# A change to a kernel

A Trainium2 kernel in Tile. Each change is traced through the code before it is run; then its result is given, and at the end why.

## The inputs

From the reference program:

~~~python
kernel_name = 'mk_seq_preln_d2_jaxref_r4_9938b0'
~~~

The reference program's inputs, by name, type and shape:

~~~text
L0_attn_x: float32 [4, 1024, 256]
L0_attn_W_qkv: float32 [256, 768]
L0_attn_W_out: float32 [256, 256]
L0_ffn_gate_w: float32 [256, 8]
L0_ffn_gate_b: float32 [8]
L0_ffn_rw1: float32 [8, 256, 512]
L0_ffn_rb1: float32 [8, 512]
L0_ffn_rw2: float32 [8, 256, 512]
L0_ffn_rb2: float32 [8, 512]
L0_ffn_rw3: float32 [8, 512, 256]
L0_ffn_rb3: float32 [8, 256]
L0_ffn_sw1: float32 [2, 256, 512]
L0_ffn_sb1: float32 [2, 512]
L0_ffn_sw2: float32 [2, 256, 512]
L0_ffn_sb2: float32 [2, 512]
L0_ffn_sw3: float32 [2, 512, 256]
L0_ffn_sb3: float32 [2, 256]
L1_attn_wq: float32 [256, 256]
L1_attn_bq: float32 [256]
L1_attn_wk: float32 [256, 256]
L1_attn_bk: float32 [256]
L1_attn_wv: float32 [256, 256]
L1_attn_bv: float32 [256]
L1_attn_wo: float32 [256, 256]
L1_attn_bo: float32 [256]
L1_attn_gamma: float32 [256]
L1_attn_beta: float32 [256]
L1_ffn_gate_w: float32 [256, 8]
L1_ffn_experts: float32 [8, 256, 256]
~~~

## The kernel

This version passes the check below. Parts that the changes do not touch are left out, as marked.

~~~python
from contextlib import ExitStack
import concourse.bass as bass
import concourse.tile as tile
from concourse import mybir
from concourse._compat import with_exitstack
from concourse.masks import make_identity
F32 = mybir.dt.float32
F32R = mybir.dt.float32r
BF16 = mybir.dt.bfloat16
I32 = mybir.dt.int32
U32 = mybir.dt.uint32
AF = mybir.ActivationFunctionType
ALU = mybir.AluOpType
AX = mybir.AxisListType
PSUM = bass.MemoryType.PSUM
P = 128
D = 256
NB = 4
S = 1024
NT = NB * S // P
UT = 4
UN = UT * P
NU = NT // UT
H = 16
DH = 16
WIN = 64
E = 8
FF = 512
NF = FF // P
CAP = S // E
RB_LOG = 8
RB = 1 << RB_LOG
RBLOCKS = 2 * NT * P // RB + E - 1
EPS = 1e-5
CLIP = 1e-6
NEG = -1e30
# ... lines 37 to 70 left out
):
    nc = tc.nc
    mm = nc.tensor.matmul
    const = ctx.enter_context(tc.tile_pool(name="const", bufs=1))
    small = ctx.enter_context(tc.tile_pool(name="small", bufs=3))
    env = {}
    def open_psum(stack, **tags):
        env["ps"] = {
            tag: (stack.enter_context(tc.tile_pool(name=f"ps_{tag}", bufs=bufs, space=PSUM, reuse_waits="tile")), banks)
            for tag, (banks, bufs) in tags.items()
        }
    def psum(tag):
        pool, banks = env["ps"][tag]
        return pool.tile([P, 512 * banks], F32, tag=tag, name=f"ps_{tag}")
    def two_banks():
        return psum("two")
    def y_bank():
        return psum("y")
    def one_bank():
        return psum("one")
# ... lines 91 to 93 left out
    for i in range(NT):
        xt = const.tile([P, D], F32, tag=f"x{i}", name=f"x{i}")
        nc.sync.dma_start(out=xt, in_=x_rows[i * P : (i + 1) * P, :])
        x_t.append(xt)
    ident = const.tile([P, P], F32, tag="ident", name="ident")
    make_identity(nc, ident)
    identb = const.tile([P, P], BF16, tag="identb", name="identb")
    make_identity(nc, identb)
    eps_t = const.tile([P, 1], F32, tag="eps", name="eps_t")
    nc.vector.memset(eps_t, EPS)
    Q_PARTS = (0, 0, 0, 1, 1, 2)
    K_PARTS = (0, 1, 2, 0, 1, 0)
    def inverse_root(dst, var):
        n = var.shape[1]
        def tiny(name, dtype=F32):
            return small.tile([P, n], dtype, tag=f"{name}{n}", name=name)
# ... lines 110 to 114 left out
        for k in range(3):
            nc.vector.tensor_tensor(t, y, half, ALU.mult)
            nc.vector.tensor_tensor(t, t, y, ALU.mult)
            nc.vector.scalar_tensor_tensor(dst if k == 2 else y, t, 1.5, y, ALU.add, ALU.mult)
    def statistics(tiles):
        n = len(tiles)
        mv = small.tile([P, n, 2], F32, tag="mvn", name="mvn")
        for j, t in enumerate(tiles):
            st = small.tile([P, 6], F32, tag="st", name="st")
            nc.vector.bn_stats(st, t)
            nc.vector.bn_aggr(mv[:, j, :], st)
        rstd = small.tile([P, n], F32, tag="rstdn", name="rstdn")
        inverse_root(rstd, mv[:, :, 1])
        return mv, rstd
    def transposed(tiles):
        tp = one_bank()
        for jj in range(2):
            for kc in range(2):
                nc.tensor.transpose(
                    tp[:, kc * D + jj * P : kc * D + (jj + 1) * P],
                    tiles[jj][:, kc * P : (kc + 1) * P],
                    ident,
                )
        return tp.rearrange("p (k t) -> p k t", k=2)
    def split_transposed(tiles, pool, bufs=None):
        n = len(tiles) * P
        xh = pool.tile([P, 2, n], F32R, tag="xh", name="xh", bufs=bufs)
        xl = pool.tile([P, 2, n], F32R, tag="xl", name="xl", bufs=bufs)
        for j2 in range(len(tiles) // 2):
            split_pair(xh, xl, j2, tiles)
        return xh, xl
    def split_pair(xh, xl, j2, tiles):
        src = transposed(tiles[2 * j2 : 2 * j2 + 2])
        hi = xh[:, :, j2 * D : (j2 + 1) * D]
        nc.scalar.copy(hi, src)
        nc.vector.tensor_tensor(xl[:, :, j2 * D : (j2 + 1) * D], src, hi.bitcast(F32), ALU.subtract)
    def mm3(dst, lhs, rhs, lcols, rcols, first=True, last=True):
        n = 0
        for kc in range(2):
            for a, b in ((0, 0), (0, 1), (1, 0)):
                mm(
                    dst,
                    lhsT=lhs[a][:, kc, lcols],
                    rhs=rhs[b][:, kc, rcols],
                    start=(first and n == 0),
                    stop=(last and n == 5),
                )
                n += 1
    def three_parts(dst, src, bias=None):
        left = env["p"].tile([P, 512], F32, tag="left3", name="left3", bufs=2)
        if bias is None:
            nc.scalar.copy(dst[:, 0], src)
            nc.vector.tensor_tensor(left, src, dst[:, 0], ALU.subtract)
        else:
            nc.scalar.activation(dst[:, 0], src, AF.Identity, bias=bias)
            nc.vector.scalar_tensor_tensor(left, src, bias, dst[:, 0], ALU.add, ALU.subtract)
        nc.scalar.copy(dst[:, 1], left)
        nc.gpsimd.tensor_tensor(dst[:, 2], left, dst[:, 1], ALU.subtract)
    def bf16_parts(dst, src):
        left = small.tile([P, src.shape[1]], F32, tag="left", name="left")[: src.shape[0]]
        nc.vector.tensor_copy(dst[:, 0], src)
        nc.vector.tensor_tensor(left, src, dst[:, 0], ALU.subtract)
        nc.vector.tensor_copy(dst[:, 1], left)
        nc.vector.tensor_tensor(dst[:, 2], left, dst[:, 1], ALU.subtract)
    def head_rows(pool, w, name):
        t = pool.tile([P, 2, D], F32, name=name)
        for r in range(4):
            nc.scalar.dma_start(
                out=t[32 * r : 32 * r + 32],
                in_=w.rearrange("(r g x) e -> r x g e", r=4, g=2)[r],
            )
        return t
    def scale_shift(dst, lo, hi):
        n = hi - lo
        mv = small.tile([P, n, 2], F32, tag=f"mv{n}", name="mv")
        for j in range(n):
            st = small.tile([P, 6], F32, tag="st", name="st")
            nc.vector.bn_stats(st, x_t[lo + j])
            nc.vector.bn_aggr(mv[:, j, :], st)
        inverse_root(dst[:, 0, lo:hi], mv[:, :, 1])
        nc.vector.scalar_tensor_tensor(
            dst[:, 1, lo:hi], mv[:, :, 0], -1.0, dst[:, 0, lo:hi], ALU.mult, ALU.mult
        )
    def normal(dst, i, st):
        nc.scalar.activation(
            dst, x_t[i], AF.Identity, bias=st[:, 1, i : i + 1], scale=st[:, 0, i : i + 1]
        )
    def normalised_context(oT):
        q = env["p"].tile([P, 2, 2, 2, 2, 32], F32, tag="oq", name="oq", bufs=2)
        nc.vector.transpose(q.rearrange("p a g s b c -> p (a g s b c)"), oT)
        rec = small.tile([P, 16, 1], F32, tag="recn", name="recn")
        flat = q.rearrange("p a g s b c -> p (a g s b) c")
        nc.vector.reciprocal(rec, flat[:, :, DH : DH + 1])
        o = env["p"].tile([P, 2, 2, 2, 2, DH], F32, tag="on", name="on", bufs=2)
# ... lines 209 to 216 left out
        cT = env["p"].tile([P, 2, P], F32, tag="cTn", name="cTn", bufs=2)
# ... lines 218 to 221 left out
    dram0 = ctx.enter_context(tc.tile_pool(name="d0", bufs=1, space=bass.MemoryType.DRAM))
    x_rout = dram0.tile([RBLOCKS * RB, D], F32, name="x_rout")
    y_rout = dram0.tile([RBLOCKS * RB, D], F32, name="y_rout")
    pick_row = const.tile([P, 2, NT], I32, tag="pick_row", name="pick_row")
    pick_gate = const.tile([P, 2, NT], F32, tag="pick_gate", name="pick_gate")
    stat_f = const.tile([P, 2, NT], F32, tag="stat_f", name="stat_f")
    lg = const.tile([P, NT, E], F32, tag="lg", name="lg")
    with ExitStack() as lc:
        wpool = lc.enter_context(tc.tile_pool(name="a0_w", bufs=1))
        pool = env["p"] = lc.enter_context(tc.tile_pool(name="a0", bufs=2))
        dram = lc.enter_context(tc.tile_pool(name="a0_d", bufs=2, space=bass.MemoryType.DRAM))
        open_psum(lc, two=(2, 2), one=(1, 4))
        VT = 2
        VN = VT * P
        NV = NT // VT
        w_hi = wpool.tile([P, 2, 3 * D], F32R, name="w_hi")
        w_lo = wpool.tile([P, 2, 3 * D], F32R, name="w_lo")
        for m in range(3):
            cols = slice(m * D, (m + 1) * D)
            raw = pool.tile([P, 2, D], F32, tag="xh", name="raw")
# ... lines 242 to 248 left out
        gw = wpool.tile([P, 2, E], F32, name="gw")
        nc.scalar.dma_start(out=gw, in_=gate0_w.rearrange("(k p) e -> p k e", p=P))
        gb = wpool.tile([P, 1, E], F32, name="gb")
        nc.gpsimd.dma_start(out=gb[:, 0], in_=gate0_b.partition_broadcast(P))
        mask_q, mask_k = [], []
        for first in range(2):
            mq = wpool.tile([P, 2, 192], BF16, name=f"mask_q{first}")
# ... lines 256 to 264 left out
            mk = wpool.tile([P, 8, WIN], BF16, name=f"mask_k{first}")
# ... lines 266 to 280 left out
        for n in range(4):
            q_st.append(wpool.tile([P, H, VN], BF16, name=f"q0_st{n}"))
            kt = wpool.tile([P, H, WIN + VN], BF16, name=f"k0_st{n}")
            nc.gpsimd.memset(kt[96:], -1.0)
            k_st.append(kt)
            vt = wpool.tile([P, 2 * VT, H, 32], F32, name=f"v0_st{n}")
            nc.gpsimd.memset(vt.rearrange("p w h c -> p (w h) c")[:, :, DH:], 1.0)
            v_st.append(vt)
        zeros = wpool.tile([P, 1, D], F32, name="zeros")
        nc.gpsimd.memset(zeros, 0.0)
        ZB = RBLOCKS * RB // P // 6
        stat0 = wpool.tile([P, 2, NT], F32, name="stat0")
        def clear_rows(n: int):
            nc.sync.dma_start(
                out=x_rout[n * ZB * P : (n + 1) * ZB * P].rearrange("(j p) d -> p j d", p=P),
                in_=zeros.to_broadcast([P, ZB, D]),
            )
        def begins(u: int) -> bool:
            return u % (S // VN) == 0
        def prepare(u: int):
            n = u % 4
            if u % 4 == 0:
                scale_shift(stat0, VT * u, VT * (u + 4))
                yield
            if begins(u):
                nc.gpsimd.memset(k_st[n][:96, :, :WIN], 0.0)
                nc.gpsimd.memset(v_st[n][:WIN, 0, :, :DH], 0.0)
            else:
                nc.gpsimd.tensor_scalar(
                    k_st[n][:96, :, :WIN], k_st[(u - 1) % 4][:96, :, VN:], 1.0, 0.0, ALU.mult, ALU.add
                )
            tiles = []
            for j in range(VT):
                xn = pool.tile([P, D], F32, tag="xnu", name="xnu", bufs=2 * VT)
                normal(xn, VT * u + j, stat0)
                tiles.append(xn)
            yield
            xh, xl = split_transposed(tiles, pool)
            yield
            pss, all_parts = [], []
            for m in range(2):
                ps = one_bank()
                for h2 in range(2):
                    lo = m * D + h2 * P
                    mm3(ps[:, h2 * VN : (h2 + 1) * VN], w0, (xh, xl), slice(lo, lo + P), slice(0, VN))
                pss.append(ps)
                yield
                parts = pool.tile([P, 3, 2, VN], BF16, tag="parts", name="parts")
                three_parts(parts.rearrange("p i h t -> p i (h t)"), ps)
                all_parts.append(parts)
            vt = v_st[n]
            ps = one_bank()
            for j in range(VT):
                mm3(ps[:, j * D : (j + 1) * D], (xh, xl), w0, slice(j * P, (j + 1) * P), slice(2 * D, 3 * D))
            yield
            for j in range(VT):
                nc.scalar.copy(
                    vt[:, 2 * j + 1, :, :DH],
                    ps[:, j * D : (j + 1) * D].rearrange("p (h d) -> p h d", h=H),
                )
            for m, parts_of in enumerate((Q_PARTS, K_PARTS)):
                scratch = dram.tile([3, D, VN], BF16, tag=f"qk{m}", name=f"qk{m}")
                nc.sync.dma_start(
                    out=scratch.rearrange("i (h p) t -> p (i h) t", h=2),
                    in_=all_parts[m].rearrange("p i h t -> p (i h) t"),
                )
                dst = q_st[n] if m == 0 else k_st[n][:, :, WIN:]
                for blk, i in enumerate(parts_of):
                    nc.sync.dma_start(
                        out=dst[DH * blk : DH * blk + DH],
                        in_=scratch[i].rearrange("(c d) t -> d c t", d=DH),
                    )
                yield
            for j in range(VT):
                if j > 0 or not begins(u):
                    src = vt[WIN:, 2 * j - 1] if j else v_st[(u - 1) % 4][WIN:, 2 * VT - 1]
                    nc.sync.dma_start(out=vt[:WIN, 2 * j], in_=src)
                nc.sync.dma_start(out=vt[WIN:, 2 * j], in_=vt[:WIN, 2 * j + 1])
        tops = {}
        def maxima(u: int, j: int, n: int):
            q, k = q_st[u % 4], k_st[u % 4]
            if n == 0:
                tops[u, j] = small.tile([P, H], F32, tag="tops", name="tops")
            sc = two_banks()
            for b in range(2):
                dst = sc[:, b * 512 : b * 512 + 384]
                for s in range(2):
                    h = 4 * n + 2 * b + s
                    mm(
                        dst[:, s * 192 : (s + 1) * 192],
                        lhsT=q[:96, h, j * P : (j + 1) * P],
                        rhs=k[:96, h, j * P : j * P + 192],
                        start=(s == 0), stop=False, skip_group_check=True,
                    )
                mm(
                    dst, lhsT=identb, rhs=mask_q[int(begins(u) and j == 0)],
                    start=False, stop=True, skip_group_check=True,
                )
            nc.vector.tensor_reduce(
                tops[u, j][:, 4 * n : 4 * n + 4],
                sc.rearrange("p (b c) -> p b c", b=2)[:, :, :384].rearrange("p b (s k) -> p b s k", s=2),
                AX.X,
                ALU.max,
            )
            if n == 3:
                streams.append(top_rows(u, j))
        def top_rows(u: int, j: int):
            q = q_st[u % 4]
            mp = small.tile([P, 3, H], BF16, tag="mp", name="mp")
            bf16_parts(mp, tops.pop((u, j)))
            yield
            ps = env["ps"]["one"][0].tile([3 * H, P], BF16, tag="one", name="mT_ps")
            nc.tensor.transpose(ps, mp.rearrange("p i h -> p (i h)"), identb)
            mT = small.tile([3 * H, P], BF16, tag="mT", name="mT")
            nc.scalar.copy(mT, ps)
            yield
            scratch = dram.tile([3, H, P], BF16, tag="m_d", name="m_d", bufs=4)
            nc.gpsimd.dma_start(out=scratch.rearrange("i h t -> (i h) t"), in_=mT)
            nc.gpsimd.dma_start(out=q[96:99, :, j * P : (j + 1) * P], in_=scratch)
        held = {}
        def weights(u: int, j: int, w: int):
# ... lines 402 to 404 left out
            for b in range(2):
                dst = sc[:, b * 512 : (b + 1) * 512]
                for s in range(8):
                    h = 8 * b + s
                    mm(
                        dst[:, s * WIN : (s + 1) * WIN],
                        lhsT=k[:99, h, t0 : t0 + P],
                        rhs=q[:99, h, t0 : t0 + WIN],
                        start=(s == 0), stop=False, skip_group_check=True,
                    )
                mm(
                    dst, lhsT=identb, rhs=mask_k[int(begins(u) and j == 0 and w == 0)],
                    start=False, stop=True, skip_group_check=True,
                )
            pt = pool.tile([P, H, WIN], F32, tag="pT", name="pT", bufs=3)
            nc.scalar.activation(pt.rearrange("p h q -> p (h q)"), sc, AF.Exp)
            return pt
        def sums(u: int, j: int, pts):
# ... lines 423 to 442 left out
            if j == VT - 1:
                streams.append(gate(u))
        def gate(u: int):
            i = u * VT
# ... lines 447 to 449 left out
            for j in range(VT):
                xn = pool.tile([P, D], F32, tag="xnu", name="xnu", bufs=2 * VT)
# ... lines 452 to 454 left out
            xT = pool.tile([P, 2, VN], F32, tag="left3", name="xT")
# ... lines 456 to 473 left out
            )
        streams = []
        def step():
            for s in list(streams):
                if next(s, streams) is streams:
                    streams.remove(s)
        for u in range(-3, NV):
            if u + 3 < NV:
                streams.append(prepare(u + 3))
            if 0 <= u < 6:
                clear_rows(u)
            for n in range(4 * VT):
                step()
                if 0 <= u + 1 < NV:
                    maxima(u + 1, n // 4, n % 4)
                if u >= 0 and n % 2 == 0:
                    j, w = n // 4, n // 2 % 2
                    if w == 0:
                        pts = []
                    pts.append(weights(u, j, w))
                if u >= 0 and n % 4 == 3:
                    streams.append(sums(u, n // 4, pts))
        while streams:
            step()
    with ExitStack() as lc:
        wpool = lc.enter_context(tc.tile_pool(name="f0_w", bufs=1))
        epool = lc.enter_context(tc.tile_pool(name="f0_e", bufs=2))
        pool = lc.enter_context(tc.tile_pool(name="f0", bufs=2))
        NE = E + 2
        open_psum(lc, two=(2, 2), one=(1, 2), y=(1, 2))
        def split(raw, hi, lo, engines=("vector", "vector"), scale=None):
            if scale is not None:
                nc.scalar.mul(raw, raw, scale)
            if engines[0] == "gpsimd":
                nc.gpsimd.tensor_scalar(hi, raw, 1.0, 0.0, ALU.mult, ALU.add)
            elif engines[0] == "scalar":
                nc.scalar.copy(hi, raw)
            else:
                nc.vector.tensor_copy(hi, raw)
            getattr(nc, engines[1]).tensor_tensor(lo, raw, hi.bitcast(F32), ALU.subtract)
        def load_expert(w1, w2, w3, engines, scale=None):
            parts = []
            for n, w in enumerate((w1, w2, w3)):
                shape = [P, 2, FF] if n < 2 else [P, NF, D]
                raw = epool.tile(shape, F32, tag=f"raw{n}", name="raw", bufs=1)
                nc.sync.dma_start(out=raw, in_=w)
                hi = epool.tile(shape, F32R, tag=f"hi{n}", name="hi")
                lo = epool.tile(shape, F32R, tag=f"lo{n}", name="lo")
                split(raw, hi, lo, engines[n], scale if n == 2 else None)
                parts.append((hi, lo))
            return parts
# ... lines 525 to 536 left out
        gp = gc.enter_context(tc.tile_pool(name="f0_g", bufs=1))
        b3_raw = gp.tile([3 * NE, D], F32, name="b3_raw")
# ... lines 539 to 541 left out
        b3 = wpool.tile([3 * NE, D], F32R, name="b3")
        b3_lo = gp.tile([3 * NE, D], F32, name="b3_lo")
# ... lines 544 to 547 left out
        bT = wpool.tile([P, NE, 2, NF], F32, name="bT")
        for n, (rb, sb) in enumerate(((rb1, sb1), (rb2, sb2))):
            b_raw = gp.tile([NE, FF], F32, tag="b_raw", name="b_raw")
# ... lines 551 to 561 left out
        bT_d = dram0.tile([E, P, 2 * NF], F32, name="bT_d")
# ... lines 563 to 566 left out
        def t3(name, dtype=F32):
            return gp.tile([P, NT, E], dtype, name=name)
        def t2(name):
            return gp.tile([P, NT, 1], F32, name=name)
        def wide(a):
            return a.to_broadcast([P, NT, E])
        down_i = wpool.tile([P, E], I32, name="down_i")
        nc.gpsimd.iota(down_i, pattern=[[-1, E]], base=E, channel_multiplier=0)
        down = wpool.tile([P, 1, E], F32, name="down")
        v.tensor_copy(down[:, 0, :], down_i)
        before = wpool.tile([P, P], BF16, name="before")
        nc.gpsimd.memset(before, 1.0)
        nc.gpsimd.affine_select(
            out=before, in_=before, compare_op=ALU.is_gt, fill=0.0,
            base=0, pattern=[[1, P]], channel_multiplier=-1,
        )
        ones_b = wpool.tile([P, P], BF16, name="ones_b")
        nc.gpsimd.memset(ones_b, 1.0)
        block_i = wpool.tile([P, RBLOCKS], I32, name="block_i")
        nc.gpsimd.iota(block_i, pattern=[[1, RBLOCKS]], base=0, channel_multiplier=0)
        block = wpool.tile([P, RBLOCKS, 1], F32, name="block")
# ... lines 588 to 619 left out
        flat_b = both_b.rearrange("p n e -> p (n e)")
        mm(ps[:, : NT * E], lhsT=before, rhs=flat_b, start=True, stop=True)
        mm(ps[:, NT * E :], lhsT=ones_b, rhs=flat_b, start=True, stop=True)
        row = t3("row")
# ... lines 624 to 627 left out
        a, b = total, lg
        step = 1
        while step < NT:
            v.tensor_copy(b[:, :step], a[:, :step])
            v.tensor_tensor(b[:, step:], a[:, step:], a[:, :-step], ALU.add)
            a, b = b, a
            step *= 2
        v.tensor_tensor(row, row, a, ALU.add)
        blocks_i = gp.tile([P, 1, E], I32, name="blocks_i")
        cnt = gp.tile([P, 1, E], F32, name="cnt")
# ... lines 638 to 640 left out
        ends = [gp.tile([P, 1, E], F32, name=f"ends{n}") for n in range(2)]
        v.tensor_copy(ends[0], blocks_i)
        first = gp.tile([P, 1, E], F32, name="first")
        v.tensor_scalar(first, ends[0], -1.0, None, ALU.mult)
        a, b = ends
        step = 1
        while step < E:
            v.tensor_copy(b[:, :, :step], a[:, :, :step])
            v.tensor_tensor(b[:, :, step:], a[:, :, step:], a[:, :, :-step], ALU.add)
            a, b = b, a
            step *= 2
        v.tensor_tensor(first, first, a, ALU.add)
        first_row = gp.tile([P, 1, E], F32, name="first_row")
        v.tensor_scalar(first_row, first, float(RB), None, ALU.mult)
        v.tensor_tensor(row, row, first_row.to_broadcast([P, NT, E]), ALU.add)
        rows_f = gp.tile([P, 2, NT], F32, name="rows_f")
# ... lines 657 to 662 left out
        cmp = gp.tile([P, RBLOCKS, E], F32, name="cmp")
# ... lines 664 to 669 left out
        of_f = gp.tile([P, RBLOCKS], F32, name="of_f")
        v.tensor_reduce(of_f, cmp, AX.X, ALU.add)
        v.tensor_scalar(of_f, of_f, -1.0, None, ALU.add)
        block_of = wpool.tile([P, RBLOCKS], I32, name="block_of")
        v.tensor_copy(block_of, of_f)
        share = gp.tile([P, NT, NE], F32, name="share")
        nc.gpsimd.memset(share, 0.5)
        v.tensor_tensor(share[:, :, :E], both, pr, ALU.mult)
        sh = wpool.tile([P, NT, 3 * NE], F32R, name="sh")
# ... lines 679 to 682 left out
        spool = lc.enter_context(tc.tile_pool(name="f0_s", bufs=2))
        def hidden(w, x, bias, f, n, hi_engine):
            ps = two_banks()
            for m in range(2):
                mm3(ps[:, m * n : (m + 1) * n], w[m], x, slice(f * P, (f + 1) * P), slice(0, n))
            act = spool.tile([P, n], F32, tag="act", name="act")
            nc.scalar.activation(act, ps[:, :n], AF.Silu, bias=bias[:, 0, f : f + 1])
            glu = spool.tile([P, n], F32, tag="glu", name="glu")
            v.scalar_tensor_tensor(glu, ps[:, n : 2 * n], bias[:, 1, f : f + 1], act, ALU.add, ALU.mult)
            gh = spool.tile([P, n], F32R, tag=f"gh{n}", name="gh", bufs=3 * UN // n)
            gl = spool.tile([P, n], F32R, tag=f"gl{n}", name="gl", bufs=3 * UN // n)
            split(glu, gh, gl, (hi_engine, "vector"))
            return gh, gl
        no_rows = wpool.tile([1, 512], BF16, name="no_rows")
        nc.gpsimd.memset(no_rows, 0.0)
        def half(banks, j):
            return banks[j // 2][:, (j % 2) * D : (j % 2 + 1) * D]
        def outward(dst, g, w3, f, j, first, last):
            for t, (a, b) in enumerate(((0, 0), (0, 1), (1, 0))):
                mm(
                    dst,
                    lhsT=g[a][:, j * P : (j + 1) * P],
                    rhs=w3[b][:, f],
                    start=(first and t == 0),
                    stop=(last and t == 2),
                    skip_group_check=True,
                )
        chunks = [(e, f) for e in range(2) for f in range(NF)]
        for u in range(NU):
            tiles = []
            for j in range(UT):
                i = u * UT + j
                xn = spool.tile([P, D], F32, tag="xn", name="xn", bufs=2 * UT)
# ... lines 716 to 726 left out
            for n in chunks + [None]:
# ... lines 728 to 731 left out
                if waiting is not None:
                    if ys is None:
                        ys = [y_bank() for _ in range(2)]
                        for ps in ys:
                            mm(ps, lhsT=no_rows[:, :P], rhs=no_rows, start=True, stop=False, skip_group_check=True)
                    we, wf, wg = waiting
                    for j in range(UT):
                        outward(half(ys, j), wg, shared[we][2], wf, j, False, False)
                waiting = g
            tp = one_bank()
# ... lines 742 to 745 left out
            shT = spool.tile([3 * NE, UN], F32R, tag="shT", name="shT")
            nc.scalar.copy(shT, tp[: 3 * NE])
            for j in range(UT):
                mm(
                    half(ys, j),
                    lhsT=shT[:, j * P : (j + 1) * P],
                    rhs=b3,
                    start=False,
                    stop=True,
                    skip_group_check=True,
# ... lines 756 to 759 left out
        def ready(j: int):
            e = nc.sync.value_load(block_of[0:1, j : j + 1], min_val=0, max_val=E - 1)
            one = bass.ds(e, 1)
            xr = pool.tile([P, RB // P, D], F32, tag="xr", name="xr")
# ... lines 764 to 766 left out
            bias = pool.tile([P, 2, NF], F32, tag="bias", name="bias")
# ... lines 768 to 778 left out
        def finish(j: int, w, gs):
            ps = y_bank()
            for k in range(RB // P):
                for f in range(NF):
                    outward(half([ps], k), gs[f], w[2], f, k, f == 0, f == NF - 1)
            y = spool.tile([P, RB // P, D], F32, tag="glu", name="y")
            nc.scalar.copy(y.rearrange("p k d -> p (k d)"), ps)
            nc.sync.dma_start(
                out=y_rout[j * RB : (j + 1) * RB].rearrange("(k p) d -> p k d", p=P), in_=y
            )
        now, waiting = ready(0), None
        for j in range(RBLOCKS):
            w, x2, bias = now
            gs = []
            for f in range(NF):
                gs.append(hidden(w, x2, bias, f, RB, "scalar"))
                if f == 0 and waiting is not None:
                    finish(*waiting)
                if f == 0 and j + 1 < RBLOCKS:
                    now = ready(j + 1)
            waiting = (j, w, gs)
        finish(*waiting)
    def gathered(i: int):
        ygs = []
        for k in range(2):
            yg = env["p"].tile([P, D], F32, tag="xnu", name="yg", bufs=UT)
            nc.gpsimd.indirect_dma_start(
                out=yg[:, :],
                out_offset=None,
                in_=y_rout[:, :],
                in_offset=bass.IndirectOffsetOnAxis(ap=pick_row[:, k, i : i + 1], axis=0),
            )
            ygs.append(yg)
        return ygs
    def combine(i: int, ygs):
        for k in range(2):
            nc.vector.scalar_tensor_tensor(
                x_t[i], ygs[k], pick_gate[:, k, i : i + 1], x_t[i], ALU.mult, ALU.add
            )
    f1 = ctx.enter_context(tc.tile_pool(name="f1", bufs=1))
    f1_d = ctx.enter_context(tc.tile_pool(name="f1_d", bufs=1, space=bass.MemoryType.DRAM))
    BE = NB * E
    TB = S // P
    xn_d = [f1_d.tile([S, D], F32, name=f"xn_d{b}") for b in range(NB)]
    y_d = [f1_d.tile([E * CAP, D], F32, name=f"y_d{b}") for b in range(NB)]
    gw1 = f1.tile([P, 2, E], F32, name="gw1")
    nc.sync.dma_start(out=gw1, in_=gate1_w.rearrange("(k p) e -> p k e", p=P))
    ones = f1.tile([P, P], F32, name="ones")
    nc.gpsimd.memset(ones, 1.0)
    stat3, gates = stat_f, lg
    slot_gate = f1.tile([P, BE], F32, name="slot_gate")
    slot_tok = f1.tile([P, BE], F32, name="slot_tok")
    slot_row = f1.tile([P, BE], I32, name="slot_row")
    streams = []
    def step():
        env["step"] += 1
        for s in list(streams):
            if next(s, streams) is streams:
                streams.remove(s)
    def steps(n: int):
        for _ in range(n):
            yield
    def turn(n=3, rank=1):
        env["tickets"] += 1
        ticket = (rank, env["tickets"])
        env["queue"].append(ticket)
        while env["step"] < env["free"] or min(env["queue"]) != ticket:
            yield
        env["queue"].remove(ticket)
        env["free"] = env["step"] + n
    def gates_of(u: int):
        i = u * UT
        yield from steps(env["lag"] // 2)
        scale_shift(stat3, i, i + UT)
        yield from steps(env["lag"])
        for j2 in range(UT // 2):
            tiles = []
            for j in (2 * j2, 2 * j2 + 1):
                xn = env["p"].tile([P, D], F32, tag="y", name="xn3", bufs=UT + 1)
                normal(xn, i + j, stat3)
                t = (i + j) % TB
                nc.sync.dma_start(out=xn_d[(i + j) // TB][t * P : (t + 1) * P], in_=xn)
                tiles.append(xn)
            yield
            yield from turn(2, 2)
            xT = env["p"].tile([P, 2, D], F32, tag="left3", name="xT3")
            nc.scalar.copy(xT, transposed(tiles))
            yield
            yield from turn(2, 2)
            ps = one_bank()
            for jj in range(2):
                for kc in range(2):
                    mm(
                        ps[:, jj * E : (jj + 1) * E],
                        lhsT=xT[:, kc, jj * P : (jj + 1) * P],
                        rhs=gw1[:, kc],
                        start=(kc == 0),
                        stop=(kc == 1),
                    )
            yield
            nc.vector.tensor_scalar(
                gates[:, i + 2 * j2 : i + 2 * j2 + 2],
                ps[:, : 2 * E].rearrange("p (j e) -> p j e", j=2),
                CLIP,
                None,
                ALU.max,
            )
        env["gated"] = u
    def choose(b0: int, b1: int):
        nb = b1 - b0
# ... lines 889 to 891 left out
        for _ in range(8):
            part = small.tile([P, nb, E], F32, tag=f"part{nb}", name="part")
# ... lines 894 to 899 left out
            rc = small.tile([P, nb, 1, E], F32, tag=f"rc{nb}", name="rc")
            nc.vector.reciprocal(rc[:, :, 0], ps[:, :n].rearrange("p (b e) -> p b e", b=nb))
            nc.vector.tensor_tensor(by_seq, by_seq, rc.to_broadcast([P, nb, TB, E]), ALU.mult)
            rsum = small.tile([P, nb * TB, 1], F32, tag=f"rsum{nb}", name="rsum")
# ... lines 904 to 906 left out
            nc.vector.tensor_tensor(g, g, rsum.to_broadcast([P, nb * TB, E]), ALU.mult)
        while not env["roomy"]:
            yield
        by_tile = env["p"].tile([P, TB, n], F32, tag="left3", name="by_tile")
# ... lines 911 to 914 left out
        w = env["p"].tile([P, E, 2, D], F32, tag="raw1", name="w_e", bufs=1)
        nc.sync.dma_start(out=w, in_=experts.rearrange("e (k p) f -> p e k f", p=P))
        space = env["p"].tile([n, 3, S], F32, tag="raw0", name="space", bufs=1)
# ... lines 918 to 945 left out
        slots = slice(b0 * E, b1 * E)
# ... lines 947 to 950 left out
        for e in range(E):
            for b in range(b0, b1):
                while env["open"] >= env["most_open"]:
                    yield
                env["open"] += 1
                streams.append(expert(b, e, w[:, e]))
                yield
    def expert(b: int, e: int, w):
        n = b * E + e
        xg = env["p"].tile([P, D], F32, tag="xnu", name="xg", bufs=UT)
# ... lines 961 to 972 left out
        xgT = env["p"].tile([P, 2, P], F32, tag=("xh", "xl")[env["turned"] % 2], name="xgT", bufs=env["vx"])
        env["turned"] += 1
        nc.scalar.copy(xgT.rearrange("p k t -> p (k t)"), ps[:, :D])
        yield
        yield from turn(2, 2)
        ps = one_bank()
        for kc in range(2):
            mm(ps[:, :D], lhsT=xgT[:, kc], rhs=w[:, kc], start=(kc == 0), stop=(kc == 1))
        yield
        yg = env["p"].tile([P, D], F32, tag="vx", name="yg", bufs=env["vx"])
        nc.scalar.activation(yg, ps[:, :D], AF.Copy, scale=slot_gate[:, n : n + 1])
        nc.sync.dma_start(out=y_d[b][e * CAP : (e + 1) * CAP, :], in_=yg)
        env["open"] -= 1
    with ExitStack() as lc:
        wpool = lc.enter_context(tc.tile_pool(name="a1_w", bufs=1))
        pool = env["p"] = lc.enter_context(tc.tile_pool(name="a1", bufs=2))
        dram = lc.enter_context(tc.tile_pool(name="a1_d", bufs=2, space=bass.MemoryType.DRAM))
        HN = S // H
        open_psum(lc, two=(2, 2), w=(1, 2), one=(1, 1), o=(1, 1))
        UH = UN // HN
        GH = 4
        NG = NT * P // HN // GH
        wqkv = []
        for n, (w, f) in enumerate(((wq, DH**-0.5), (wk, None), (wv, None))):
            raw = pool.tile([P, 2, D], F32, tag=("xh", "xl")[n % 2], name="raw", bufs=1)
            nc.sync.dma_start(out=raw, in_=w.rearrange("(k p) e -> p k e", p=P))
            hi = wpool.tile([P, 2, D], F32R, name=f"w1_hi{n}")
            lo = wpool.tile([P, 2, D], F32R, name=f"w1_lo{n}")
            if f is not None:
                nc.scalar.mul(raw, raw, f)
            nc.vector.tensor_copy(hi, raw)
            nc.vector.tensor_tensor(lo, raw, hi.bitcast(F32), ALU.subtract)
            wqkv.append((hi, lo))
        wo_t = head_rows(wpool, wo, "wo1")
        b_cols = []
        for n, b in enumerate((bq, bk)):
            t = wpool.tile([P, 2], F32, name=f"b1_{n}")
            with nc.allow_non_contiguous_dma(reason="256 values once"):
                nc.sync.dma_start(out=t, in_=b.rearrange("(k p) -> p k", p=P))
            b_cols.append(t)
        nc.vector.tensor_scalar(b_cols[0], b_cols[0], DH**-0.5, None, ALU.mult)
        rows_b = []
        for n, a in enumerate((gamma, beta, bo)):
            t = wpool.tile([P, D], F32, name=f"rows_b{n}")
            nc.gpsimd.dma_start(out=t, in_=a.partition_broadcast(P))
            rows_b.append(t)
        gamma_b, beta_b, bo_b = rows_b
        bv_f = wpool.tile([3, D], F32, name="bv_f")
        nc.gpsimd.dma_start(out=bv_f, in_=bv.partition_broadcast(3))
        bv_p = wpool.tile([3, 3, D], BF16, name="bv_p")
        bf16_parts(bv_p, bv_f)
        bv3 = wpool.tile([3, D], BF16, name="bv3")
        for i in range(3):
            nc.sync.dma_start(out=bv3[i : i + 1], in_=bv_p[i : i + 1, i])
        ones3 = wpool.tile([3, P], BF16, name="ones3")
        nc.gpsimd.memset(ones3, 1.0)
        q_st, k_st, v_st = [], [], []
        for n in range(3):
            q_st.append(wpool.tile([P, GH, H, HN], BF16, name=f"q_st{n}"))
            kt = wpool.tile([P, GH, H, HN], BF16, name=f"k_st{n}")
            nc.gpsimd.memset(kt[96:], -1.0)
            k_st.append(kt)
            vt = wpool.tile([P, 2, GH // 2, 8, 32], F32, name=f"v_st{n}")
            nc.gpsimd.memset(vt.rearrange("p a j k c -> p (a j k) c")[:, :, DH:], 1.0)
            v_st.append(vt)
        stat1 = wpool.tile([P, 2, NT], F32, name="stat1")
        def fetch(u: int):
            for i in range(u * UT, (u + 1) * UT):
                ygs = gathered(i)
                yield from steps(5)
                combine(i, ygs)
                yield
        def prepare(u: int):
            begun, lead = env["step"], 32 if u else 0
            scale_shift(stat1, u * UT, (u + 1) * UT)
            yield from steps(12 if u else 1)
            tiles = []
            for j in range(UT):
                xn = pool.tile([P, D], F32, tag="xnu", name="xnu", bufs=UT)
                normal(xn, u * UT + j, stat1)
                tiles.append(xn)
            yield
            xh = pool.tile([P, 2, UN], F32R, tag="xh", name="xh", bufs=1)
            xl = pool.tile([P, 2, UN], F32R, tag="xl", name="xl", bufs=1)
            for j2 in range(UT // 2):
                yield from turn()
                split_pair(xh, xl, j2, tiles)
            raws = []
            for n, parts_of in enumerate((Q_PARTS, K_PARTS)):
                scratch = dram.tile([3, D, UN], BF16, tag=f"qk{n}", name=f"qk{n}")
                parts = pool.tile([P, 3, 2, UN], BF16, tag="parts", name="parts", bufs=1)
                for h2 in range(2):
                    yield from turn()
                    ps = one_bank()
                    mm3(ps, wqkv[n], (xh, xl), slice(h2 * P, (h2 + 1) * P), slice(0, UN))
                    yield
                    three_parts(parts[:, :, h2], ps, b_cols[n][:, h2 : h2 + 1])
                    yield
                nc.sync.dma_start(
                    out=scratch.rearrange("i (h p) t -> p (i h) t", h=2),
                    in_=parts.rearrange("p i h t -> p (i h) t"),
                )
                raw = pool.tile([96, H, UN], BF16, tag=f"raw{n}", name=f"raw{n}", bufs=1)
                for blk, i in enumerate(parts_of):
                    nc.sync.dma_start(
                        out=raw[DH * blk : DH * blk + DH],
                        in_=scratch[i].rearrange("(c d) t -> d c t", d=DH),
                    )
                raws.append(raw)
            for g in (2 * u, 2 * u + 1):
                while env["step"] < begun + (lead + GH * 8 + 4 if g % 2 else lead + 5):
                    yield
                vt = v_st[g % 3]
                vx = pool.tile([P, 2, 8, DH], F32, tag="vx", name="vx", bufs=1)
                yield from turn()
                ps = one_bank()
                for j in range(2):
                    t = 2 * (g % 2) + j
                    dst = ps[:, j * D : (j + 1) * D]
                    mm3(dst, (xh, xl), wqkv[2], slice(t * P, (t + 1) * P), slice(0, D), last=False)
                    mm(dst, lhsT=ones3, rhs=bv3, start=False, stop=True)
                yield
                src = ps.rearrange("p (j k c d) -> p j k c d", j=2, c=2, d=DH)
                for a in range(2):
                    rows = slice(64 * a, 64 * a + 64)
                    nc.scalar.copy(vt[rows, a, :, :, :DH], src[rows, :, :, a])
                    nc.scalar.copy(vx[rows], src[rows, :, :, 1 - a])
                yield
                for a in range(2):
                    nc.sync.dma_start(
                        out=vt[64 - 64 * a : 128 - 64 * a, a, :, :, :DH].rearrange(
                            "p j k d -> p (j k) d"
                        ),
                        in_=vx[64 * a : 64 * a + 64].rearrange("p j k d -> p (j k) d"),
                    )
                for hh in range(GH):
                    h = (g % 2) * GH + hh
                    for n, st in enumerate((q_st, k_st)):
                        dst, src = st[g % 3][:96, hh], raws[n][:, :, h * HN : (h + 1) * HN]
                        if n == 0:
                            nc.vector.tensor_copy(dst, src)
                        else:
                            nc.gpsimd.tensor_scalar(dst, src, 1.0, 0.0, ALU.mult, ALU.add)
                    yield
            env["roomy"] = u == NU - 1
        tops = {}
        def maxima(g: int, hh: int, qt: int):
            q, k_ = q_st[g % 3][:, hh], k_st[g % 3][:, hh]
            if (hh % 2, qt) == (0, 0):
                tops[g] = small.tile([P, 2, 8], F32, tag="tops", name="tops")
            sc = two_banks()
            for kk in range(2):
                mm(
                    sc[:, kk * 512 : (kk + 1) * 512],
                    lhsT=q[:96, 2 * qt : 2 * qt + 2].rearrange("p c t -> p (c t)"),
                    rhs=k_[:96, 8 * kk : 8 * kk + 8].rearrange("p c t -> p (c t)"),
                    start=True,
                    stop=True,
                )
            nc.vector.tensor_reduce(tops[g][:, hh % 2, qt : qt + 1], sc, AX.X, ALU.max)
            if (hh % 2, qt) == (1, 7):
                streams.append(top_rows(g, hh - 1, tops.pop(g)))
        def top_rows(g: int, hh: int, top):
            mp = small.tile([P, 3, 16], BF16, tag="mp", name="mp")
            bf16_parts(mp, top.rearrange("p h q -> p (h q)"))
            yield
            yield from turn(2, 0)
            ps = env["ps"]["one"][0].tile([48, P], BF16, tag="one", name="mT_ps")
            nc.tensor.transpose(ps, mp.rearrange("p i n -> p (i n)"), identb)
            yield
            mT = small.tile([48, P], BF16, tag="mT", name="mT")
            nc.scalar.copy(mT, ps)
            yield
            scratch = dram.tile([3, 2, H, HN], BF16, tag="m_d", name="m_d", bufs=4)
            nc.gpsimd.dma_start(out=scratch.rearrange("i h (q c) t -> (i h q) (c t)", c=2), in_=mT)
            nc.gpsimd.dma_start(
                out=q_st[g % 3][96:99, hh : hh + 2].rearrange("p h c t -> p (h c t)"),
                in_=scratch.rearrange("i h c t -> i (h c t)"),
            )
        def weights(g: int, hh: int, k: int):
            q, k_ = q_st[g % 3][:, hh], k_st[g % 3][:, hh]
            pt = pool.tile([P, 1024], F32, tag="pT", name="pT", bufs=4)
            for qq in range(2):
                sc = psum("w")
                mm(
                    sc,
                    lhsT=k_[:99, 2 * k : 2 * k + 2].rearrange("p c t -> p (c t)"),
                    rhs=q[:99, 8 * qq : 8 * qq + 8].rearrange("p c t -> p (c t)"),
                    start=True,
                    stop=True,
                )
                nc.scalar.activation(pt[:, qq * 512 : (qq + 1) * 512], sc, AF.Exp)
            return pt
        held = {}
        def sums(g: int, hh: int, k: int, pt):
            if (hh % 2, k) == (0, 0):
                held["oT"] = psum("o")
            for r in range(4):
                mm(
                    held["oT"][32 * r : 32 * r + 32, (hh % 2) * D : (hh % 2 + 1) * D],
                    lhsT=v_st[g % 3][:, hh % 2, hh // 2, k],
                    rhs=pt[:, r * D : (r + 1) * D],
                    start=(k == 0),
                    stop=(k == 7),
                )
            if (hh % 2, k) == (1, 7):
                streams.append(output(g * GH // 2 + hh // 2, held.pop("oT")))
        def output(i: int, oT):
            oT_s = pool.tile([P, 512], F32, tag="left3", name="oT_s")
            nc.scalar.copy(oT_s, oT)
            yield
            y = pool.tile([P, D], F32, tag="y", name="y", bufs=UT + 1)
            normal(y, i, stat1)
            cT = normalised_context(oT_s)
            nc.gpsimd.tensor_tensor(y, y, bo_b, ALU.add)
            yield
            yield from turn(2)
            y_ps = one_bank()
            for gp in range(2):
                mm(y_ps[:, :D], lhsT=cT[:, gp], rhs=wo_t[:, gp], start=(gp == 0), stop=(gp == 1))
            yield
            nc.vector.tensor_tensor(y, y, y_ps[:, :D], ALU.add)
            yield
            ys = held.setdefault("ys", [])
            ys.append(y)
            if len(ys) < UT:
                return
            del held["ys"]
            mv, rstd = statistics(ys)
            yield
            add = nc.vector if i == NT - 1 else nc.gpsimd
            for j in range(UT):
                nc.vector.tensor_scalar(
                    ys[j], ys[j], mv[:, j, 0:1], rstd[:, j : j + 1], ALU.subtract, ALU.mult
                )
                add.tensor_tensor(ys[j], ys[j], gamma_b, ALU.mult)
                add.tensor_tensor(ys[j], ys[j], beta_b, ALU.add)
                xt = x_t[i - UT + 1 + j]
                add.tensor_tensor(xt, xt, ys[j], ALU.add)
                yield
            env["lag"] = 12 if i < NT - 1 else 1
            streams.append(gates_of(i // UT))
        env.update(step=0, free=0, tickets=0, turned=0, queue=[], open=0, most_open=2, gated=-1, roomy=False, vx=1)
        waiting, chosen = [], []
        UB = NU // NB
        for _ in fetch(0):
            pass
        for g in range(-2, NG):
            for n in range(GH * 8):
                u = g // 2 + 2
                if g == -2 and n == 0:
                    streams.append(prepare(0))
                if g % 2 == 0 and n == 6 and u < NU:
                    streams.append(fetch(u))
                if g % 2 and n == 0 and u < NU:
                    streams.append(prepare(u))
                step()
                if 0 <= g + 1 < NG:
                    maxima(g + 1, n // 8, n % 8)
                if g >= 0:
                    waiting.append((g, n // 8, n % 8, weights(g, n // 8, n % 8)))
                    if len(waiting) > (3 if waiting[0][1] % 2 == 0 and waiting[0][2] < 1 else 2):
                        sums(*waiting.pop(0))
                    if len(waiting) > 2 and waiting[0][2] > 0:
                        sums(*waiting.pop(0))
                if env["gated"] == NU - UB - 1 and not chosen:
                    chosen.append(choose(0, NB - 1))
                    streams.append(chosen[0])
        for w in waiting:
            sums(*w)
        while env["gated"] < NU - 1 or len(streams) > 0:
            step()
    with ExitStack() as lc:
        wpool = lc.enter_context(tc.tile_pool(name="f1_w", bufs=1))
        pool = env["p"] = lc.enter_context(tc.tile_pool(name="f1_p", bufs=2))
        open_psum(lc, two=(2, 2), one=(1, 4))
        env.update(vx=4, most_open=4)
        place_i = wpool.tile([P, S], I32, name="place_i")
        nc.gpsimd.iota(place_i, pattern=[[1, S]], base=0, channel_multiplier=0)
        place = wpool.tile([P, S], F32, name="place")
        nc.vector.tensor_copy(place, place_i)
        slot_i = wpool.tile([P, BE], I32, name="slot_i")
        nc.gpsimd.iota(slot_i, pattern=[[0, BE]], base=1, channel_multiplier=1)
        slot_col = wpool.tile([P, BE, BE], BF16, name="slot_col")
        nc.gpsimd.memset(slot_col, 0.0)
        nc.vector.tensor_copy(
            slot_col.rearrange("p n m -> p (n m)")[:, :: BE + 1], slot_i
        )
        number_i = wpool.tile([P, E], I32, name="number_i")
        nc.gpsimd.iota(number_i, pattern=[[1, E]], base=0, channel_multiplier=0)
        number = wpool.tile([P, 1, E], F32, name="number")
        nc.vector.tensor_copy(number[:, 0, :], number_i)
        first_slot = wpool.tile([P, 1, E], F32, name="first_slot")
        nc.vector.tensor_scalar(first_slot, number, float(CAP), -1.0, ALU.mult, ALU.add)
        def collect(b0: int, b1: int):
            nb = b1 - b0
            n0, nn = b0 * E, nb * E
            rank_ps = two_banks()
            for n in range(nn):
                hot = pool.tile([P, S], BF16, tag="hot", name="hot", bufs=3)
                nc.vector.tensor_scalar(hot, place, slot_tok[:, n0 + n : n0 + n + 1], None, ALU.is_equal)
                for hf in range(2):
                    mm(
                        rank_ps[:nn, hf * 512 : (hf + 1) * 512],
                        lhsT=slot_col[:, n, :nn],
                        rhs=hot[:, hf * 512 : (hf + 1) * 512],
                        start=(n == 0),
                        stop=(n == nn - 1),
                    )
                yield
            rankT = wpool.tile([nn, S], F32, name=f"rankT{b0}")
            nc.scalar.copy(rankT, rank_ps[:nn, :])
            yield
            ps = one_bank()
            for t in range(TB):
                nc.tensor.transpose(
                    ps[:, t * nn : (t + 1) * nn], rankT[:, t * P : (t + 1) * P], ident[:nn, :nn]
                )
            TBB = TB * nb
            def t3(name):
                return wpool.tile([P, TBB, E], F32, name=f"{name}{b0}")
            rank = t3("rank")
            nc.scalar.copy(rank.rearrange("p n e -> p (n e)"), ps[:, : TBB * E])
            yield
            key = t3("key")
            nc.vector.tensor_scalar(key, rank, float(E), None, ALU.mult)
            nc.vector.tensor_tensor(key, key, number.to_broadcast([P, TBB, E]), ALU.add)
            best = wpool.tile([P, TBB, 1], F32, name=f"best{b0}")
# ... lines 1301 to 1304 left out
            taken = wpool.tile([P, TBB], F32, name=f"taken{b0}")
            nc.vector.tensor_scalar(taken, best[:, :, 0], E - 0.5, None, ALU.is_gt)
            src_f = wpool.tile([P, TBB], F32, name=f"src_f{b0}")
            nc.vector.tensor_reduce(src_f, key, AX.X, ALU.add)
            nc.vector.tensor_tensor(src_f, src_f, taken, ALU.mult)
            src_row = wpool.tile([P, TBB], I32, name=f"src_row{b0}")
            nc.vector.tensor_copy(src_row, src_f)
            yield
            for b in range(b0, b1):
                for t in range(TB):
                    i, n = b * TB + t, t * nb + b - b0
                    yr = pool.tile([P, D], F32, tag="yr", name="yr", bufs=6)
# ... lines 1317 to 1328 left out
        rest = collect(0, NB - 1)
        streams.append(last)
        streams.append(rest)
        while streams:
            step()
        for _ in collect(NB - 1, NB):
            pass
_INS = [
    "L0_attn_x", "L0_attn_W_qkv", "L0_attn_W_out",
# ... lines 1338 to 1344 left out
_OUTS = [((NB, S, D), "float32")]
def kernel(**inputs):
# ... lines 1347 to 1350 left out
    from concourse.bass_utils import run_bass_kernel_spmd as _run
    nc = _bacc.Bacc("TRN2", target_bir_lowering=False, num_devices=1)
    arrays, args = {}, []
    for name in _INS:
        a = _np.ascontiguousarray(inputs[name])
        arrays[f"in_{name}_dram"] = a
        args.append(nc.dram_tensor(f"in_{name}_dram", a.shape, _mybir.dt.from_np(a.dtype), kind="ExternalInput").ap())
    for i, (shape, dtype) in enumerate(_OUTS):
        dt = _mybir.dt.from_np(_np.dtype(dtype))
        args.append(nc.dram_tensor(f"out_{i}_dram", shape, dt, kind="ExternalOutput").ap())
# ... lines 1361 to 1366 left out
~~~

## The check

Each version is built for the chip and then run in the instruction-level simulator with its race detector on. The run must end, and the outputs must be finite and agree with the reference within bounds. A version can fail by a data race, a semaphore race, a deadlock, NaN or inf, wrong values, a read of memory that it has not written, or a refusal by the build. The simulator fills memory that was never written with NaN and refuses most reads of bytes that still belong to an earlier tile. Tile gives a tile its slot at its first write; tiles of one tag take their slots in the order in which the code first writes them, while other ready work may be reordered; a deadlock over slots is found when the kernel is built. The race detector takes semaphore waits and drains, with what follows from them, as order. Queue order serves between TensorE's matmuls and transposes, except in the row-tile case below; on another engine it does not order a compute instruction's write after an earlier compute instruction's read, whatever the distance. It also counts as data races, when nothing orders them, two engines on one PSUM bank and 32-partition quadrant, reads included; two matmuls from different row tiles of one tiling mode into one bank and quadrant; and two Pool instructions in which different Q7 cores both read or both write the same 16 partitions, the cores being counted from each operand's start partition. A wait on an engine's compute instruction covers its earlier compute instructions. Most reads of SBUF or PSUM bytes last written under another tensor's name are refused, padding included.

## Change 1, to the kernel above

~~~diff
--- before.py
+++ after.py
@@ -1043,7 +1043,7 @@
                 combine(i, ygs)
                 yield
         def prepare(u: int):
-            begun, lead = env["step"], 32 if u else 0
+            begun, lead = env["step"], LEAD if u else 0
             scale_shift(stat1, u * UT, (u + 1) * UT)
             yield from steps(12 if u else 1)
             tiles = []
@@ -1215,17 +1215,17 @@
         env.update(step=0, free=0, tickets=0, turned=0, queue=[], open=0, most_open=2, gated=-1, roomy=False, vx=1)
         waiting, chosen = [], []
         UB = NU // NB
-        for _ in fetch(0):
-            pass
+        LEAD = 44
+        for u in range(2):
+            for _ in fetch(u):
+                pass
+        streams.append(prepare(0))
         for g in range(-2, NG):
             for n in range(GH * 8):
-                u = g // 2 + 2
-                if g == -2 and n == 0:
-                    streams.append(prepare(0))
-                if g % 2 == 0 and n == 6 and u < NU:
-                    streams.append(fetch(u))
-                if g % 2 and n == 0 and u < NU:
-                    streams.append(prepare(u))
+                for stream, before in ((fetch, LEAD + 26), (prepare, LEAD)):
+                    u, off = divmod(n + g * GH * 8 + before, 2 * GH * 8)
+                    if off == 0 and 0 < u + 1 < NU:
+                        streams.append(stream(u + 1))
                 step()
                 if 0 <= g + 1 < NG:
                     maxima(g + 1, n // 8, n % 8)
~~~

### Trace

1. Hunks in order.
 - In `prepare`, the constant 32 in `lead` becomes `LEAD`. This sets when the v part reads `xh`, `xl`, and when `vx`, `v_st`, `q_st` and `k_st` are written.
 - Before the loop, `LEAD = 44` is set, `fetch(0)` and `fetch(1)` are drained in full, and `prepare(0)` is appended. This touches `x_t`, tag "xnu" and the gathers from `y_rout`.
 - In the loop, three conditions become one `divmod` rule for starting `fetch` and `prepare`. It sets the code order of tags "xnu", "xh", "xl", "parts", "raw0", "raw1", "vx" and PSUM tag "one".

2. Names. `LEAD` is a local of the kernel function, read by the closure `prepare` only when the generator first runs. `prepare(0)` is appended after `LEAD = 44`, and its body starts in `step()`. Is it unbound at any read? No: the assignment comes before every `next`. The new loop variable `u` is overwritten by the divmod, and `step`, `fetch` and `prepare` do not read it from outside.

3. Start times, with T = 32g + n running from -64.
 - Before the change, `prepare(0)` starts at T = -64, `fetch(1)` at -58, `prepare(1)` at -32, `fetch(2)` at 6 and `prepare(2)` at 32.
 - After it, `prepare` needs T + 44 divisible by 64. T = -44 gives u = 0, so `prepare(1)`; T = 20 gives `prepare(2)`. The last, u + 1 = 7, comes at T = 340.
 - `fetch` needs T + 70 divisible by 64. T = -70 lies outside the loop, which is why `fetch(1)` is drained ahead. T = -6 gives `fetch(2)`, and u + 1 = 7 comes at T = 314.
 - u = -1 is excluded by `0 < u + 1`. Each unit starts exactly once.

4. Does `scale_shift(stat1, ...)` in `prepare(2)` come before the last `combine` of `fetch(2)`? A tile of `fetch` takes six nexts, so the fourth combine is at next 24, T = -6 + 23 = 17. `prepare(2)` starts at T = 20. The rows are combined first. For unit 1 the drain `for _ in fetch(u)` puts all four combines ahead of the loop. This closes.

5. When does `prepare(0)` read its `xh`, `xl` for the last time? Its `lead` is 0 and begun is T = -64.
 - Offset 0 does `scale_shift`; offset 1 `normal`; offsets 2 and 5 the two `split_pair` calls, since a `turn()` holds for 3.
 - The q and k products take turns at 8, 11, 14 and 17.
 - The v part for g = 0 takes its turn at 20, and its four `hh` steps end at 25.
 - For g = 1 the wait is `begun + (lead + GH * 8 + 4 ...)`, which is begun + 36, T = -28. Only then may `mm3(dst, (xh, xl), wqkv[2], ...)` be written into the code, once the turn is won.

6. When does `prepare(1)` first write its `xh`? It begins at T = -44.
 - `steps(12)` yields at T = -44 to -33; `normal` runs at T = -32, then a yield.
 - At T = -31 it asks for a turn. Nobody else is queued: `prepare(0)` is in its begun + 36 loop, `free` was set to offset 23 (T = -41), no `top_rows` exists before T = -17 (`maxima` of g = 0 starts at T = -32 and ends its pair 15 trips later), and no `output` or `gates_of` stream exists.
 - So `split_pair(xh, xl, 0, tiles)` is emitted at T = -31, before the last product of step 5.

7. Is that order harmful? The tile is `pool.tile([P, 2, UN], F32R, tag="xh", name="xh", bufs=1)`, so there is one slot, held by unit 0 until its last reader, the g = 1 v product. Unit 1's first write, `nc.scalar.copy(hi, src)`, must wait for that product. A mere wait would be harmless if the product could go ahead.

8. Can the product go ahead? It writes `ps = one_bank()`. In this phase `open_psum(lc, two=(2, 2), w=(1, 2), one=(1, 1), o=(1, 1))` gives tag "one" a single buffer. At T = -31, `split_pair` took `src = transposed(...)`, also from `one_bank()`, and its transposes write it first. Their inputs, the `xnu` tiles and `ident`, do not depend on the v product. That tile is released only after its readers, `nc.scalar.copy(hi, src)` and the vector subtraction into `xl`.

9. The cycle, then: the copy into unit 1's `xh` waits for the release of unit 0's `xh`; that waits for the g = 1 v product; that product waits for the "one" slot; the slot waits for the copy. Could reordering take the v product's `ps` first? No: tiles of one tag are first written in code order, and T = -31 precedes the v product.
 - The v product's own place: at T = -28 `prepare(0)` draws a ticket after `prepare(1)`'s second ticket, drawn at T = -31, so the second `split_pair` also goes ahead of it and the product lands at T = -25.

10. Check against the old timing, to see that the count is sound. Before, `prepare(1)` began at T = -32 and reached `split_pair` at T = -19, while the v product of unit 0 was written at T = -28. The order was the reverse, so the slot freed.
 - In steady state the old v product came at begun + 68, 4 steps into the next unit's 64-step period, ahead of its step 13. With 44 it comes at begun + 80, 16 steps in, behind step 13. `prepare(2)` would write `xh` at T = 33 at the earliest, against T = 36 for unit 1's last v product. The same inversion recurs, though turns from other streams may shift it there.

11. Remaining places, briefly. `raw0` and `raw1` also have `bufs=1`. In the steady case unit u's `raw0` lands near offset 27 by the turn order, while unit u-1's last `hh` copies land near 24, so that pair stays in order. "xnu" tiles from the two drained fetches are read by `combine` right away, so their four slots recycle. In `prepare`, `vx` is written only in the v part, whose absolute time is unchanged by 44 less 12. The left-out lines of `weights` are not needed for the cycle.

12. Weighing. The start rule and the fetch order hold. The lengthened lead makes unit 1's `xh` precede unit 0's last read of its own `xh`, with one "xh" slot and one "one" bank. The cycle is fixed by code order, so it holds on every schedule and needs no race or data value to appear. The forecast is a deadlock over slots, found when the kernel is built.

Verdict before the run: it deadlocks (chance of passing: 3 in 100).

### Result

The version deadlocked.

~~~text
DeadlockException: Deadlock detected!
Tile ps_one_16030 (needed by I-16031, InstMatmult from kernel.py::133) is waiting for a slot of tag 'one' of pool 'ps_one' (bufs=1); all of that tag's slots are held by ps_one_16010.
Tile xh_16008 (needed by I-16015, InstTensorCopy from kernel.py::149) is waiting for a slot of tag 'xh' (without tag= or offset=, a tile's tag is its name) of pool 'a1' (bufs=1); all of that tag's slots are held by xh_15850.
Tile xnu_16887 (needed by I-16888, InstActivation from kernel.py::199) is waiting for a slot of tag 'xnu' (without tag= or offset=, a tile's tag is its name) of pool 'a1' (bufs=4); all of that tag's slots are held by xnu_15999, xnu_16001, xnu_16883, xnu_16885.
Tile mp_16891 (needed by I-16893, InstTensorCopy from kernel.py::175) is waiting for a slot of tag 'mp' (without tag= or offset=, a tile's tag is its name) of pool 'small' (bufs=3); all of that tag's slots are held by mp_16157, mp_16278, mp_16575.
If the tiles on a line above must be live at the same time, raise bufs= for their tag or give some of them another tag.
  line 1361, in kernel: with _tile.TileContext(nc, schedule_with_timeline_sim=True) as tc:
~~~

## Trying a fix

Step 9 found this cycle: `ps_one_16030` is unit 0's g = 1 v product, `ps_one_16010` unit 1's `transposed` bank, and `xh_16008` waits for `xh_15850`. `split_pair` needs a wait for the previous unit's last v product, drawn before its turn; `LEAD` and the start rule can stay.

~~~diff
--- before.py
+++ after.py
@@ -1053,4 +1053,6 @@
                 tiles.append(xn)
             yield
+            while env["v_done"] < 2 * u - 1:
+                yield
             xh = pool.tile([P, 2, UN], F32R, tag="xh", name="xh", bufs=1)
             xl = pool.tile([P, 2, UN], F32R, tag="xl", name="xl", bufs=1)
@@ -1092,4 +1094,5 @@
                     mm3(dst, (xh, xl), wqkv[2], slice(t * P, (t + 1) * P), slice(0, D), last=False)
                     mm(dst, lhsT=ones3, rhs=bv3, start=False, stop=True)
+                env["v_done"] = g
                 yield
                 src = ps.rearrange("p (j k c d) -> p j k c d", j=2, c=2, d=DH)
@@ -1217,4 +1220,5 @@
         UB = NU // NB
         LEAD = 44
+        env["v_done"] = -1
         for u in range(2):
             for _ in fetch(u):
~~~

Every write of `xh` and `xl` now follows the previous unit's last product in code order. Unit 1 splits at T = -25 and -22 instead of -31, still ahead of the old -19. The wait holds no ticket, so it cannot block the product. `raw0` then comes about nine steps after the last `hh` copies. The remaining risk is shifted turns among `output`, `gates_of` and `prepare`, on tags "left3" and "y", which looks small. Chance of passing: 84 in 100.

The patched version passed the check.

The run confirms that the wait before `split_pair` ends the deadlock; the patched version was not run on a chip. It cures the fault, with no more order than needed, and gives up part of the head start: unit 1's first split moves from T = -31 to -25. The cause's "`ps_one_16030` is unit 0's g = 1 v product" is false: line 133 is the `nc.tensor.transpose` in `transposed`, so it is the second split's bank. `raw0` and `raw1` still rely on turn timing.

## Why change 1 failed

The deciding rule stands with the check: tiles of one tag are first written in code order, so the late reader's "one" tile cannot overtake the new stage's banks. Before the change, `if g % 2 and n == 0` started `prepare(1)` late enough that its split followed unit 0's last v product. Only that spacing protected the single "xh" slot. `env["v_done"]` now states the order itself, before a ticket is drawn.

On a chip. The build stops while the instructions are being ordered, so no program exists and nothing reaches a chip.

The trace in hindsight. Steps 6 to 9 decided it and hold: "`split_pair(xh, xl, 0, tiles)` is emitted at T = -31", with one "xh" and one "one" slot. The ids bear out step 9's correction: three later `maxima` trips of four ids run from 16017 to 16028, then `vx` is 16029 and the second split's bank 16030, ahead of the v product. Step 10's later inversion was never reached in the failing version, since the build stopped, and the patched version rules it out by its wait. Step 11's `raw0` order took part in the passing run, but no run tested it alone. Its claim that the v part's time is unchanged holds only for when that part asks for its turn: by step 9 unit 0's last product moves from T = -28 to -25 in the failing version's code order, and the write of `vx`, one step behind it, from T = -27 to -24.

To carry over. When a change moves the start of a software-pipelined stage, compare the code position of its first write to each tag whose slots may all be held with the last reader that frees one of them. Check whether that reader also needs a slot, in PSUM or SBUF, that the new stage takes first and holds until its own blocked write is done.
